# A change to a kernel

A Trainium2 kernel in Tile. Each change is traced through the code before it is run; then its result is given, and at the end why.

## The inputs

The reference program's inputs, by name, type and shape:

~~~text
x: float32 [16, 1024, 256]
adj: int32 [1024, 1024]
L0_gnn_W: float32 [256, 256]
L0_gnn_a: float32 [128]
L1_gnn_W: float32 [256, 256]
L1_gnn_a: float32 [512, 1]
L2_gnn_W: float32 [256, 256]
L2_gnn_a: float32 [4, 128]
L3_gnn_W: float32 [256, 256]
L3_gnn_a: float32 [512, 1]
~~~

## The kernel

This version passes the check below.

~~~python
import math
from contextlib import ExitStack
import concourse.bass as bass
import concourse.tile as tile
from concourse import mybir
from concourse._compat import with_exitstack
from concourse.masks import make_identity
F32 = mybir.dt.float32
BF16 = mybir.dt.bfloat16
I32 = mybir.dt.int32
U8 = mybir.dt.uint8
U16 = mybir.dt.uint16
AF = mybir.ActivationFunctionType
ALU = mybir.AluOpType
AX = mybir.AxisListType
PSUM = bass.MemoryType.PSUM
P = 128
EPS = 1e-5
SHIFT = 60.0
STREAMS = 4
WBUFS = 17
HBUFS = 5
FOUR = (-8, -8, -5, 0, 2, 1, 4, 5, 5, 5, 5, 3, 4.5, 5, 5, 5, 5, 6, 8, 8, 10)
SHORT = (-4, -4, -4, 0, 2, 1, 4, 5, 5, 5, 5, 3, 4.5, 5, 5, 5, 5, 6, 8, 8, 10)
ONE = (2, 2, 2, 3, 4, 3, 5, 7, 7, 7, 7, 4, 7, 8, 8, 8, 8, 8, 11, 11, 12)
SOON = (0, 0, 0, 1, 2, 1, 3, 4, 4, 5, 5, 2, 5, 6, 6, 7, 7, 7, 8, 8, 10)
FIRST = (-4, -4, -4, -2, -0.9, -1, -1, -0.8, -0.8, -0.8, -0.8, 0, 0, 1, 1, 1, 1, 1, 2, 2, 4)
TIGHT = (4, 4, 4, 5, 6, 5, 7, 8, 8, 8, 8, 6, 8, 9, 9, 9, 9, 9, 10, 10, 12)
LATE = (0, 0, 0, 1, 2, 1, 3, 4, 4, 4, 4, 2, 4, 5, 5, 5, 5, 5, 6, 6, 8)
LAYERS = [
    (4, 0.2, 0, 0),
    (1, 0.2, 0, 0),
    (4, 0.2, 128, 1),
    (1, 0.01, 0, 1),
]
@with_exitstack
def kernel_body(ctx: ExitStack, tc: tile.TileContext, x, adj, ws, avs, out):
    nc = tc.nc
    B, N, F = x.shape
    C = N // P
    K = F // P
    HALF = C // 2
    const = ctx.enter_context(tc.tile_pool(name="const", bufs=1))
    ident = const.tile([P, P], F32, name="ident")
    make_identity(nc, ident)
    neghalf = const.tile([P, C], F32, name="neghalf")
    nc.gpsimd.memset(neghalf, -0.5)
    half1 = const.tile([P, 1], F32, name="half1")
    nc.gpsimd.memset(half1, 0.5)
    ones = const.tile([P, P], F32, name="ones")
    nc.gpsimd.memset(ones, 1.0)
    identb = const.tile([P, P], BF16, name="identb")
    masks = [const.tile([P, C, N], U8, name=f"mask{i}") for i in range(2)]
    wx = []
    for l, (H, _, _, _) in enumerate(LAYERS):
        wx.append(const.tile([P, K, F + 2 * H], F32, name=f"wx{l}"))
    nbias = [const.tile([P, 1], F32, name=f"nbias{l}") for l in range(len(LAYERS))]
    rbias = [const.tile([P, 1], F32, name=f"rbias{l}") for l in range(len(LAYERS))]
    cbias = [const.tile([P, 1], F32, name=f"cbias{l}") for l in range(len(LAYERS))]
    shift60 = const.tile([P, 1], F32, name="shift60")
    nc.gpsimd.memset(shift60, SHIFT)
    warm = const.tile([P, 1], F32, name="warm")
    xpool = ctx.enter_context(tc.tile_pool(name="xpool", bufs=STREAMS))
    prep = ctx.enter_context(tc.tile_pool(name="prep", bufs=2))
    small = ctx.enter_context(tc.tile_pool(name="small", bufs=4))
    work = ctx.enter_context(tc.tile_pool(name="work", bufs=2))
    ps_g = ctx.enter_context(tc.tile_pool(name="ps_g", bufs=2, space=PSUM))
    ps = ctx.enter_context(tc.tile_pool(name="ps", bufs=4, space=PSUM))
    dram = ctx.enter_context(tc.tile_pool(name="dram", bufs=4, space=bass.MemoryType.DRAM))
    L = len(LAYERS)
    steps = order_of_steps(B, L)
    xs = {}
    state = [dict() for _ in steps]
    def bank(*shape):
        t = ps.tile([P, 512], F32, name="bank")
        n = math.prod(shape)
        if len(shape) == 1:
            return t[:, 0:n]
        names = "abc"[:len(shape)]
        return t[:, 0:n].rearrange(f"p ({' '.join(names)}) -> p {' '.join(names)}",
                                   **dict(zip(names, shape)))
    def heads_of(t, H):
        return t[..., 0:F + H].rearrange("p c (h d) -> p c h d", h=H)
    def load_weights(l, queue=nc.sync):
        H = LAYERS[l][0]
        for k in range(K):
            queue.dma_start(out=heads_of(wx[l], H)[:, k, :, 0:F // H],
                            in_=ws[l][k * P:(k + 1) * P, :].rearrange("p (h d) -> p h d", h=H))
    def weight_columns(l):
        H, slope, hs, _ = LAYERS[l]
        D = F // H
        st = {}
        def vectors(queue=nc.sync):
            st["a"] = prep.tile([P, HALF, H, D], F32, name="e")
            queue.dma_start(
                out=st["a"][0:1, 2:4],
                in_=bass.AP(tensor=avs[l].tensor, offset=avs[l].offset,
                            ap=[[0, 1], [D, 2], [hs, H], [1, D]]))
        def spread():
            pa = bank(2, H, D)
            nc.tensor.matmul(pa.rearrange("p t h d -> p (t h d)"), lhsT=ones[0:1, :],
                             rhs=st["a"][0:1, 2:4].rearrange("p t h d -> p (t h d)"),
                             start=True, stop=True)
            nc.scalar.activation(st["a"][:, 0:2], pa, AF.Copy)
        def columns(ks=range(K)):
            for k in ks:
                for part in range(2):
                    prod = st["a"][:, 2 + part]
                    wk = heads_of(wx[l], H)[:, k]
                    nc.vector.tensor_mul(prod, wk[:, :, 0:D], st["a"][:, part])
                    nc.vector.tensor_reduce(
                        wk[:, :, D] if part else wx[l][:, k, F + H:F + 2 * H], prod, AX.X, ALU.add)
            if K - 1 not in ks:
                return
            st["sq"] = small.tile([P, K, H], F32, name="sq", bufs=1)
            wd = heads_of(wx[l], H)[:, :, :, D]
            nc.vector.tensor_tensor(st["sq"], wd, wd, op=ALU.mult)
        def bound():
            pn = bank(H)
            for k in range(K):
                nc.tensor.matmul(pn, lhsT=ones, rhs=st["sq"][:, k, :], start=(k == 0),
                                 stop=(k == K - 1))
            top = small.tile([P, 1], F32, name="top", bufs=1)
            nc.vector.tensor_reduce(top, pn, AX.X, ALU.max)
            nc.gpsimd.tensor_tensor(top, top, half1, op=ALU.pow)
            nc.gpsimd.tensor_scalar(cbias[l], top, 16.01, None, op0=ALU.mult)
            nc.gpsimd.tensor_scalar(nbias[l], top, -16.01 * slope, None, op0=ALU.mult)
            nc.gpsimd.tensor_scalar(rbias[l], top, -16.01 * (1.0 - slope), SHIFT,
                                    op0=ALU.mult, op1=ALU.add)
        return vectors, spread, columns, bound
    pairs = {}
    def mask_rows(c):
        st = {}
        def fetch_rows():
            st["raw"] = work.tile([P, N], I32, name="w", bufs=WBUFS)
            nc.sync.dma_start(out=st["raw"], in_=adj.rearrange("(p c) j -> p c j", p=P)[:, c])
        def sign():
            st["sgn"] = work.tile([P, 2, N], BF16, name="w", bufs=WBUFS)
            nc.vector.tensor_scalar(st["sgn"][:, 0], st["raw"], -1.0, 1.0, op0=ALU.max,
                                    op1=ALU.min)
        def turn():
            if c < HALF:
                if c % 2 == 0:
                    pairs[c // 2] = ps_g.tile([P, 2, C, P], BF16, name="g")
                pm = pairs[c // 2][:, c % 2]
            else:
                pm = ps.tile([P, C, P], BF16, name="bank")
            st["pm"] = pm
            sgn = st["sgn"][:, 0].rearrange("p (q c) -> p c q", c=C)
            for jc in range(C):
                nc.tensor.transpose(pm[:, jc, :], sgn[:, jc, :], identb)
        def positive():
            nc.vector.tensor_scalar(masks[0][:, :, c * P:(c + 1) * P], st["pm"], 0.0, None,
                                    op0=ALU.is_gt)
        def nonzero():
            nc.scalar.activation(masks[1][:, :, c * P:(c + 1) * P], st["pm"], AF.Square)
        return fetch_rows, sign, turn, positive, nonzero
    def load(b, parts=1):
        xs[b] = xpool.tile([P, C, F], F32, name="x")
        xb = x[b].rearrange("(p c) f -> p c f", p=P)
        for i in range(parts):
            q = slice(i * C // parts, (i + 1) * C // parts)
            nc.sync.dma_start(out=xs[b][:, q], in_=xb[:, q])
    def preparation(n):
        b, l = steps[n]
        H, slope, _, _ = LAYERS[l]
        D = F // H
        st = state[n]
        def stats(half):
            if half == 0:
                st["bn"] = small.tile([P, C, 6], F32, name="bn")
            bn = st["bn"]
            for c in range(half * HALF, (half + 1) * HALF):
                nc.vector.bn_stats(bn[:, c, :], xs[b][:, c, :])
            q = slice(half * HALF, (half + 1) * HALF)
            if n == 0:
                if half == 1:
                    combine_end(slice(0, HALF), nc.vector)
                combine(q, nc.vector)
            elif H == 1:
                combine(q, nc.gpsimd)
                combine_end(q, nc.gpsimd)
        def combine_all():
            if n == 0:
                combine_end(slice(HALF, C), nc.vector)
            elif H > 1:
                combine(slice(0, C), nc.gpsimd)
                combine_end(slice(0, C), nc.gpsimd)
        def combine(q, engine):
            bn = st["bn"]
            m0, s0, m1, s1 = (bn[:, q, i] for i in (1, 2, 4, 5))
            if q.start == 0:
                st["rstd"] = small.tile([P, C], F32, name="rstd")
                st["shift"] = small.tile([P, C], F32, name="shift")
                st["dev"] = small.tile([P, C], F32, name="dev")
            rstd, shift, dev = (st[i][:, q] for i in ("rstd", "shift", "dev"))
            engine.tensor_tensor(dev, m0, m1, op=ALU.subtract)
            engine.tensor_tensor(dev, dev, dev, op=ALU.mult)
            engine.tensor_scalar(dev, dev, 0.25, EPS, op0=ALU.mult, op1=ALU.add)
            engine.tensor_tensor(rstd, s0, s1, op=ALU.add)
            engine.tensor_scalar(rstd, rstd, 1.0 / F, None, op0=ALU.mult)
            engine.tensor_tensor(rstd, rstd, dev, op=ALU.add)
            nc.gpsimd.tensor_tensor(rstd, rstd, neghalf[:, q], op=ALU.pow)
            engine.tensor_tensor(shift, m0, m1, op=ALU.add)
        def combine_end(q, engine):
            rstd, shift = (st[i][:, q] for i in ("rstd", "shift"))
            engine.tensor_tensor(shift, shift, rstd, op=ALU.mult)
            engine.tensor_scalar(shift, shift, -0.5, None, op0=ALU.mult)
        def normalise(half):
            xn = st["xn", half] = prep.tile([P, K, HALF, P], F32, name="rows", bufs=HBUFS)
            for q in range(HALF):
                c = half * HALF + q
                nc.scalar.activation(xn[:, :, q, :],
                                     xs[b][:, c, :].rearrange("p (k i) -> p k i", k=K), AF.Relu,
                                     bias=st["shift"][:, c:c + 1], scale=st["rstd"][:, c:c + 1])
        def split(half):
            xn = st["xn", half].rearrange("p k q i -> p (k q i)").bitcast(U16)
            bits = prep.tile([P, 2, K * HALF * P], U16, name="rows", bufs=HBUFS)
            nc.scalar.activation(bits, xn.rearrange("p (n s) -> p s n", s=2), AF.Copy)
            st["turned", half] = prep.tile([P, 2, K * HALF, P], U16, name="rows", bufs=HBUFS)
            nc.sync.dma_start_transpose(
                out=st["turned", half].rearrange("p s n i -> p (s n) i"),
                in_=bits.rearrange("p s n -> p (s n)"))
        def merge(half):
            st["hT", half] = prep.tile([P, K, HALF * P], F32, name="rows", bufs=HBUFS)
            nc.scalar.activation(
                st["hT", half].rearrange("p k i -> p (k i)").bitcast(U16).rearrange(
                    "p (n s) -> p n s", s=2),
                st["turned", half].rearrange("p s n i -> p (n i) s"), AF.Copy)
        def transpose(half, k):
            if n > 1:
                (merge if k else split)(half)
                return
            if k == 0:
                st["hT", half] = prep.tile([P, K, HALF * P], F32, name="rows", bufs=HBUFS)
            pt = bank(HALF, P)
            for q in range(HALF):
                nc.tensor.transpose(pt[:, q, :], st["xn", half][:, k, q, :], ident)
            nc.scalar.activation(st["hT", half][:, k, :], pt.rearrange("p q i -> p (q i)"),
                                 AF.Copy)
        def project(c):
            if c == 0:
                st["whx"] = prep.tile([P, C, F + 2 * H], F32, name="whx", bufs=3)
                st["rcol"] = small.tile([P, C, H], F32, name="rcol")
            half, q = divmod(c, HALF)
            pw = bank(F + 2 * H)
            for k in range(K):
                nc.tensor.matmul(pw, lhsT=st["hT", half][:, k, q * P:(q + 1) * P],
                                 rhs=wx[l][:, k, :], start=(k == 0), stop=(k == K - 1))
            nc.scalar.activation(st["whx"][:, c, :], pw, AF.Copy)
            if q < HALF - 1:
                return
            s = slice(half * HALF, (half + 1) * HALF)
            wh = heads_of(st["whx"], H)[:, s]
            nc.scalar.activation(st["rcol"][:, s], wh[:, :, :, D], AF.Exp, bias=rbias[l],
                                 scale=1.0 - slope)
            nc.scalar.activation(wh[:, :, :, D], wh[:, :, :, D], AF.Exp, bias=nbias[l],
                                 scale=slope)
            nc.gpsimd.tensor_tensor(wh[:, :, :, 0:D], wh[:, :, :, 0:D],
                                    wh[:, :, :, D:D + 1].to_broadcast([P, HALF, H, D]),
                                    op=ALU.mult)
        def factors():
            gcol = st["gcol"] = small.tile([P, C, H], F32, name="gcol")
            nc.scalar.activation(gcol, st["whx"][:, :, F + H:F + 2 * H], AF.Relu, bias=cbias[l])
            nc.scalar.activation(gcol, gcol, AF.Exp, bias=shift60, scale=-(1.0 - slope))
        def rows():
            pt = bank(P)[0:C * H]
            nc.tensor.transpose(pt, st["gcol"].rearrange("p c h -> p (c h)"), ident)
            gT = small.tile([C * H, P], F32, name="gT", bufs=2)
            nc.scalar.activation(gT, pt, AF.Copy)
            st["grow"] = dram.tile([H, C, P], F32, name="grow")
            nc.sync.dma_start(out=st["grow"].rearrange("h c i -> c h i"), in_=gT)
        out = [lambda: stats(0), lambda: stats(1), combine_all, lambda: normalise(0), lambda: normalise(1)]
        for half in range(2):
            out += [lambda half=half, k=k: transpose(half, k) for k in range(K)]
            out += [lambda c=c: project(c) for c in range(half * HALF, (half + 1) * HALF)]
        out += [factors, rows, lambda: fetch_heads(n + 1), lambda: None]
        return [(at, piece) for at, piece in zip(agenda_of[n], out, strict=True)]
    def fetch(n, h):
        if n == 0 and h == 0:
            return
        gs = state[n]["gs", h] = work.tile([P, N], F32, name="gs", bufs=2)
        nc.sync.dma_start(out=gs, in_=state[n]["grow"][h].rearrange("c i -> (c i)")
                          .partition_broadcast(P))
    def broadcast(n, h):
        g = state[n]["g", h] = ps_g.tile([P, N], F32, name="g")
        if n == 0 and h == 0:
            for c in range(C):
                nc.tensor.transpose(g[:, c * P:(c + 1) * P],
                                    state[n]["gcol"][:, c, h:h + 1].to_broadcast([P, P]), ident)
            return
        nc.scalar.activation(g, state[n]["gs", h], AF.Copy)
    def weights(n, h, jc):
        w = state[n]["w", h, jc] = work.tile([P, N], F32, name="w", bufs=WBUFS)
        nc.vector.scalar_tensor_tensor(w, state[n]["g", h], state[n]["rcol"][:, jc, h:h + 1],
                                       masks[LAYERS[steps[n][1]][3]][:, jc, :],
                                       op0=ALU.max, op1=ALU.mult)
    def aggregate(n, h, i0, per):
        H = LAYERS[steps[n][1]][0]
        D = F // H
        st = state[n]
        if h == 0 and i0 == 0:
            st["y"] = work.tile([P, C, H, D + 1], F32, name="y")
        acc = bank(per, D + 1)
        cols = P // 2 if H > 1 else P
        for q in range(per):
            for jc in range(C):
                for o in range((i0 + q) * P, (i0 + q + 1) * P, cols):
                    nc.tensor.matmul(acc[o % P:o % P + cols, q, :],
                                     lhsT=st["w", h, jc][:, o:o + cols],
                                     rhs=st["whx"][:, jc, h * (D + 1):(h + 1) * (D + 1)], start=(jc == 0),
                                     stop=(jc == C - 1))
        if n == len(steps) - 1:
            b = steps[n][0]
            y = st["y"][:, i0, 0, 0:D]
            r = small.tile([P, 1], F32, name="rlast")
            nc.vector.reciprocal(r, acc[:, 0, D:D + 1])
            nc.vector.tensor_scalar(y, acc[:, 0, 0:D], r, 0.0, op0=ALU.mult, op1=ALU.max)
            nc.vector.tensor_add(xs[b][:, i0, :], xs[b][:, i0, :], y)
            nc.sync.dma_start(out=out[b].rearrange("(p c) f -> p c f", p=P)[:, i0],
                              in_=xs[b][:, i0, :])
            return
        nc.scalar.activation(st["y"][:, i0:i0 + per, h, :], acc, AF.Copy)
    def slack(n):
        return LAYERS[steps[n + 1][1]][0] == 1
    def finish(n):
        b, l = steps[n]
        H = LAYERS[l][0]
        D = F // H
        st = state[n]
        def views(half):
            s = slice(half * HALF, (half + 1) * HALF)
            return (xs[b][:, s, :].rearrange("p c (h d) -> p (c h) d", h=H),
                    st["y"][:, s, :, 0:D].rearrange("p c h d -> p (c h) d"),
                    st["r"][:, s, :].rearrange("p c h -> p (c h)"))
        def divide():
            st["r"] = small.tile([P, C, H], F32, name="r")
            nc.vector.reciprocal(st["r"], st["y"][:, :, :, D])
        def scaled(half):
            xh, yh, r = views(half)
            rb = r[:, :, None].to_broadcast([P, HALF * H, D])
            if l < L - 1:
                e = st["e", half] = prep.tile([P, HALF * H, D], F32, name="e")
                if H > 1 and slack(n):
                    nc.vector.scalar_tensor_tensor(e, yh, 0.0, rb, op0=ALU.min, op1=ALU.mult)
            nc.gpsimd.tensor_tensor(yh, yh, rb, op=ALU.mult)
            if l < L - 1 and not (H > 1 and slack(n)):
                nc.gpsimd.tensor_scalar(e, yh, 0.0, -3.0e38, op0=ALU.min, op1=ALU.max)
        def exponential(half):
            if l < L - 1:
                nc.scalar.activation(st["e", half], st["e", half], AF.Exp)
        def add(half):
            xh, yh, r = views(half)
            if l < L - 1:
                e = st["e", half]
                nc.vector.scalar_tensor_tensor(e, e, -1.0, yh, op0=ALU.add, op1=ALU.max)
                nc.gpsimd.tensor_add(xh, xh, e)
                return
            nc.vector.scalar_tensor_tensor(xh, yh, 0.0, xh, op0=ALU.max, op1=ALU.add)
        def store(half):
            nc.sync.dma_start(
                out=out[b].rearrange("(p c) f -> p c f", p=P)[:, half * HALF:(half + 1) * HALF],
                in_=xs[b][:, half * HALF:(half + 1) * HALF, :])
            if half == 1 and b + STREAMS < B:
                load(b + STREAMS)
        at = (0, 0, 0, 0, 1, 1, 1) if slack(n) and H > 1 else (0, 0, 1, 1, 2, 2, 3)
        return list(zip(at, (divide, lambda: scaled(0), lambda: scaled(1), lambda: exponential(0),
                             lambda: exponential(1), lambda: add(0), lambda: add(1)))) + (
                    [(4, lambda: store(0)), (4, lambda: store(1))] if l == L - 1 else [])
    def groups(n):
        if LAYERS[steps[n][1]][0] == 1:
            return [(0, i, 1) for i in range(C)]
        return [(h, i, HALF) for h in range(LAYERS[steps[n][1]][0]) for i in (0, HALF)]
    tiles = [(n, h, jc) for n, (b, l) in enumerate(steps) for h in range(LAYERS[l][0])
             for jc in range(C)]
    place = {t: i for i, t in enumerate(tiles)}
    done = {"tiles": 0, "g": 0, "gs": 0, "rows": 0, "free": 0, "prepared": 0}
    agenda = []
    def prepare(upto):
        while agenda and agenda[0][0] <= upto:
            _, n, piece, last = agenda.pop(0)
            piece()
            if last:
                done["prepared"] = n + 1
    def plan(n):
        new = preparation(n)
        agenda.extend((at, n, piece, i == len(new) - 1) for i, (at, piece) in enumerate(new))
        agenda.sort(key=lambda a: a[:2])
    def fetch_heads(below=0):
        done["rows"] = max(done["rows"], below)
        while done["gs"] < min(done["g"] + 2 * C, len(tiles)):
            n, h, _ = tiles[done["gs"]]
            if n >= done["rows"]:
                break
            fetch(n, h)
            done["gs"] += C
    def emit_heads(i):
        while done["g"] <= min(i + C // 2, done["tiles"] + C, len(tiles) - 1):
            n, h, _ = tiles[done["g"]]
            if n >= done["prepared"]:
                break
            broadcast(n, h)
            done["g"] += C
            fetch_heads()
    def emit_tiles(upto, must=False):
        while done["tiles"] < min(upto, len(tiles)):
            i = done["tiles"]
            if i == done["g"] and tiles[i][0] >= done["prepared"] and must:
                prepare(max(a[0] for a in agenda if a[1] == tiles[i][0]))
            emit_heads(i)
            if i >= done["g"]:
                return
            weights(*tiles[i])
            done["tiles"] += 1
    last, agenda_of = {}, []
    for n, (b, l) in enumerate(steps):
        free = -99
        if b % STREAMS in last:
            over = last[b % STREAMS] + 1
            free = 8 * over + (8 if l == 0 else 2 if LAYERS[steps[over][1]][0] == 1 else 4)
        last[b % STREAMS] = n
        start = 8 * (n - 2)
        kind = ONE if LAYERS[l][0] == 1 else SOON if n < 5 else FOUR
        if kind is FOUR and free > start + kind[0]:
            kind = SHORT
        if kind is ONE and free > start + kind[0]:
            kind = TIGHT
        if free > start + kind[0]:
            kind = LATE
            start = max(free, agenda_of[-1][0] + 5, start - LATE[7])
        agenda_of.append([start + k for k in kind] if n > 1 else FIRST)
        if n > 2:
            assert agenda_of[n][7] >= 8 * (n - 2)
            assert agenda_of[n][3] >= agenda_of[n - 1][12]
    ending = []
    later = {}
    with tc.manual_schedule():
        blocks = [mask_rows(c) for c in range(C)]
        layer = [weight_columns(l) for l in range(L)]
        layer[0][0](nc.scalar)
        load(0, 2)
        load_weights(0)
        for c in range(C):
            blocks[c][0]()
        load(1)
        load_weights(1)
        for i in range(2, STREAMS):
            load(i)
        nc.scalar.activation(warm, half1, AF.Exp)
        nc.vector.tensor_copy(identb, ident)
        layer[0][1]()
        first = [piece for _, piece in preparation(0)]
        order = (
            [first[0], first[1], first[3], lambda: layer[0][2](range(1)), first[2],
             lambda: layer[0][2](range(1, K)), first[5], first[6], first[4], layer[0][3]]
            + [blocks[c][1] for c in range(4)]
            + [first[7], first[8], blocks[0][2], blocks[4][1], blocks[5][1], blocks[0][3],
               first[9], first[10], blocks[1][2], blocks[6][1], blocks[7][1], blocks[1][3],
               first[11], first[12], blocks[2][2], blocks[0][4],
               lambda: prepare(-4), first[13], first[14], blocks[1][4], blocks[2][3],
               blocks[3][2], first[15], first[16], blocks[3][3]]
            + [first[17], blocks[4][2], first[18], first[19], lambda: emit_heads(0),
               blocks[5][2], blocks[6][2], blocks[4][3], blocks[4][4], blocks[5][3], blocks[5][4],
               blocks[6][3], blocks[7][2], blocks[2][4], blocks[3][4], blocks[7][3],
               lambda: prepare(-2), blocks[6][4], lambda: prepare(-1), blocks[7][4]])
        plan(1)
        planned = 2
        done["prepared"] = 1
        for piece in order:
            piece()
        emit_tiles(C, must=True)
        prepare(-0.5)
        for i in range(2, STREAMS):
            load_weights(i)
        for l, at in ((1, 1), (2, 8 * 3 + 3), (3, 8 * 5 + 3)):
            for i, piece in zip((0, 1, 2, 8), layer[l]):
                later[at + i] = piece
        for n in range(len(steps)):
            for k, (h, i0, per) in enumerate(groups(n)):
                while planned < len(steps) and min(
                        a[0] for a in agenda_of[planned:planned + 2]) <= 8 * n + k:
                    plan(planned)
                    planned += 1
                emit_tiles(place[n, h, C - 1] + 1, must=True)
                aggregate(n, h, i0, per)
                if i0 + per == C:
                    done["free"] = place[n, h, C - 1] + 1
                while ending and ending[0][0] <= k:
                    ending.pop(0)[1]()
                upto = min(done["tiles"] + (6 if per > 1 else 3), done["free"] + WBUFS)
                emit_heads(upto - 1)
                if 8 * n + k in later:
                    later[8 * n + k]()
                prepare(8 * n + k)
                emit_tiles(upto)
            for _, piece in ending:
                piece()
            ending = finish(n) if n < len(steps) - 1 else []
def order_of_steps(B, L):
    depth = B // STREAMS * L
    one = [[(k // L * STREAMS + s, k % L) for k in range(depth)] for s in range(STREAMS)]
    turns = [0, 1, 2, 0, 3, 1, 2] + [0, 3, 1, 0, 2, 1, 3, 2] * (depth // 2 - 2)
    turns += [0, 3, 1, 0, 2, 3, 1, 2, 3]
    return [one[s].pop(0) for s in turns]
_OUT = ((16, 1024, 256), "float32")
def kernel(**inputs):
    import numpy as np
    import concourse.bacc as bacc
    from concourse.bass_utils import run_bass_kernel_spmd
    nc = bacc.Bacc("TRN2", target_bir_lowering=False, num_devices=1)
    arrays, aps = {}, {}
    for name, a in inputs.items():
        a = np.ascontiguousarray(a)
        arrays[f"in_{name}"] = a
        aps[name] = nc.dram_tensor(f"in_{name}", a.shape, mybir.dt.from_np(a.dtype),
                                   kind="ExternalInput").ap()
    out = nc.dram_tensor("out_0", _OUT[0], mybir.dt.from_np(np.dtype(_OUT[1])),
                         kind="ExternalOutput").ap()
    with tile.TileContext(nc) as tc:
        kernel_body(tc, aps["x"], aps["adj"], [aps[f"L{l}_gnn_W"] for l in range(4)],
                         [aps[f"L{l}_gnn_a"] for l in range(4)], out)
    r = run_bass_kernel_spmd(nc, [arrays], core_ids=[0])
    return r.results[0]["out_0"]
~~~

## The check

Each version is built for the chip and then run in the instruction-level simulator with its race detector on. The run must end, and the outputs must be finite and agree with the reference within bounds. A version can fail by a data race, a semaphore race, a deadlock, NaN or inf, wrong values, a read of memory that it has not written, or a refusal by the build. The simulator fills memory that was never written with NaN and refuses most reads of bytes that still belong to an earlier tile. Tile gives a tile its slot at its first write; tiles of one tag take their slots in the order in which the code first writes them, while other ready work may be reordered; a deadlock over slots is found when the kernel is built.

## Change 1, to the kernel above

~~~diff
--- before.py
+++ after.py
@@ -290,11 +290,15 @@
                                     state[n]["gcol"][:, c, h:h + 1].to_broadcast([P, P]), ident)
             return
         nc.scalar.activation(g, state[n]["gs", h], AF.Copy)
+    def shares(n):
+        return LAYERS[steps[n][1]][0] > 1 and n < 3
     def weights(n, h, jc):
         w = state[n]["w", h, jc] = work.tile([P, N], F32, name="w", bufs=WBUFS)
-        nc.vector.scalar_tensor_tensor(w, state[n]["g", h], state[n]["rcol"][:, jc, h:h + 1],
-                                       masks[LAYERS[steps[n][1]][3]][:, jc, :],
-                                       op0=ALU.max, op1=ALU.mult)
+        pool = shares(n) and h > (n == 0) - 1 and jc % 4 == 3
+        engine, g = (nc.gpsimd, "gs") if pool else (nc.vector, "g")
+        engine.scalar_tensor_tensor(w, state[n][g, h], state[n]["rcol"][:, jc, h:h + 1],
+                                    masks[LAYERS[steps[n][1]][3]][:, jc, :],
+                                    op0=ALU.max, op1=ALU.mult)
     def aggregate(n, h, i0, per):
         H = LAYERS[steps[n][1]][0]
         D = F // H
~~~

### Trace

1. Hunk by hunk. `shares(n)` is true for H > 1 and n < 3; `turns` begins 0,1,2,0, so steps 0, 1, 2 all run layer 0 with H=4. In `weights`, jc=3 and 7 move to `nc.gpsimd` for every head except step 0's head 0, and they read `gs` (SBUF, tag "gs", bufs=2) instead of `g` (PSUM). The "w" tag, masks and rcol are unchanged in shape.

2. Operands. Does the Pool touch PSUM? No: gs, rcol, mask and w are all SBUF, and rcol[:, jc, h:h+1] is [P,1]. gs holds the same row that `nc.scalar.activation(g, state[n]["gs", h], AF.Copy)` copies, so values agree. The Trainium skill does not say that this opcode is refused on the Pool.

3. Names. `fetch(0, 0)` returns without a gs. The test `h > (n == 0) - 1` needs exact evaluation: for n=0 it is h > 0; for n=1 it is h > -1. The missing tile is therefore never read.

4. Lifetime of gs. Number heads 0..11 over steps 0..2. `broadcast` of head k is followed by `fetch_heads`, which fetches head k+2 into head k's slot. Formerly broadcast was the last reader. Now Pool tiles 8k+3 and 8k+7 read it too, and they come later in the code. The fetch on `nc.sync` must wait for them, together with every DMA behind it. Does any Pool work ahead of tile 8k+7 need one of those DMAs?

5. First trips. Head 1 is broadcast at i=4, and the head 3 fetch then waits for Pool tile 15. At position 0, tiles reach 14; at position 1, upto=20 emits tile 15. The layer-1 vectors and step 2's first transposing DMA queue behind the fetch, but their consumers come later. No cycle here. The broadcast of head k+2 requires done ≥ 8k+8, so that edge alone is safe.

6. Positions 2 to 5. `fetch_heads(2)` issues heads 4 and 5; head 5 needs tile 31. Step 2's second split DMA sits behind it, with its merge at 5. Tile 31 is emitted at position 4, before that merge. This also closes.

7. Step 3 is (b=0, l=1), H=1. `over`=1, free=8+4=12, start=8; ONE gives 10 < 12, so TIGHT is taken, and 12 is not above 12. Its agenda: split half 0 at 13, merge at 15, projects c=0..3 all at 16.

8. Tiles in step 1 (positions 8 to 15): upto is 49, 55, 57, 63, 65, 71, 73, 79. At position 13, `emit_heads(70)` tests 72 <= min(74, 73): head 9 is broadcast, g=80, and gs goes 88 to 96, fetching head 11. That takes head 9's slot, so it needs Pool tiles 75 and 79. `prepare(13)` then issues step 3's `nc.sync.dma_start_transpose`, behind that fetch on the same queue.

9. Position 15 emits tiles 73..78, including 75 but not 79. `prepare(15)` has already put `merge(0)` on ScalarE, waiting for the transposed data.

10. Position 16 (n=2, k=0): the must call wants 72 tiles, which exist. upto=min(85, 64+17)=81. `prepare(8 * n + k)` comes before `emit_tiles(upto)`. It runs project c=0..3; at c=3 it puts `nc.gpsimd.tensor_tensor(wh[:, :, :, 0:D], ...)` on the Pool. Only afterwards is tile 79 put on the Pool.

11. Cycle: Pool multiply of step 3 needs ScalarE's whx copy, which needs the PE projection, then hT from merge(0), then the transposing DMA. That DMA is behind the head 11 fetch, which waits for head 9's gs release, which needs Pool tile 79 behind the multiply. Could another slot break it? gs has only two; head 10 holds the other, and tags are first written in code order. The Trainium skill (GPSIMD Engine Reference) allows each Q7 core to start the next instruction once its share is done, but that does not let tile 79 pass a multiply which has not started.

12. Is code order kept? The body is under `tc.manual_schedule()`, whose internals are not printed. If it kept a strict global order, the head 3 fetch would already find no free slot. If it keeps per-engine order, step 11 closes the ring. Only free reordering across the Pool or sync queue would escape.

13. The w slots are not the obstacle: tile 79 needs tile 62's slot, and head 7's aggregates precede it. Shared Pool/VectorE ports cost time only.

14. Forecast: values and operands look sound, but the gs slot is demanded before its late Pool readers are issued. A slot deadlock is expected, most likely found at build; a refusal of the Pool opcode is the lesser risk.

Verdict before the run: it deadlocks (chance of passing: 12 in 100).

### Result

The version was refused by the build.

~~~text
ValueError: I-601: Engine Pool is invalid for TensorScalarPtr instruction. Must be DVE. A scalar_tensor_tensor runs only on the Vector engine (DVE), and the compiler refuses the program. Use nc.vector.scalar_tensor_tensor
  line 524, in kernel: kernel_body(tc, aps["x"], aps["adj"], [aps[f"L{l}_gnn_W"] for l in range(4)],
  line 499, in kernel_body: emit_tiles(upto)
  line 417, in emit_tiles: weights(*tiles[i])
  line 299, in weights: engine.scalar_tensor_tensor(w, state[n][g, h], state[n]["rcol"][:, jc, h:h + 1],
~~~

## Trying a fix

Message I-601 refuses Pool for the instruction that `scalar_tensor_tensor` builds; only DVE may run it. With `pool` true, `engine` becomes `nc.gpsimd`, first for step 0, head 1, jc=3, which is tile 11; the call at line 299 then stops the build. The changed engine choice sets it off. The repair must keep these tiles on Pool with another instruction: two `tensor_tensor` calls, a maximum with `rcol` broadcast and a product with the mask. Broadcast operands already occur on Pool in `project`. The ring of steps 8 to 11 would remain behind this refusal, since head 11 takes the slot of head 9 before tile 79 is issued. Each fetch must follow the last Pool reader of its slot, so `fetch_heads` has to wait and `emit_heads` to retry it.

~~~diff
--- before.py
+++ after.py
@@ -296,8 +296,12 @@
         w = state[n]["w", h, jc] = work.tile([P, N], F32, name="w", bufs=WBUFS)
         pool = shares(n) and h > (n == 0) - 1 and jc % 4 == 3
-        engine, g = (nc.gpsimd, "gs") if pool else (nc.vector, "g")
-        engine.scalar_tensor_tensor(w, state[n][g, h], state[n]["rcol"][:, jc, h:h + 1],
-                                    masks[LAYERS[steps[n][1]][3]][:, jc, :],
-                                    op0=ALU.max, op1=ALU.mult)
+        rc = state[n]["rcol"][:, jc, h:h + 1]
+        mask = masks[LAYERS[steps[n][1]][3]][:, jc, :]
+        if pool:
+            nc.gpsimd.tensor_tensor(w, state[n]["gs", h], rc.to_broadcast([P, N]), op=ALU.max)
+            nc.gpsimd.tensor_tensor(w, w, mask, op=ALU.mult)
+            return
+        nc.vector.scalar_tensor_tensor(w, state[n]["g", h], rc, mask,
+                                       op0=ALU.max, op1=ALU.mult)
     def aggregate(n, h, i0, per):
         H = LAYERS[steps[n][1]][0]
@@ -397,7 +401,11 @@
             if n >= done["rows"]:
                 break
+            if (done["gs"] >= 3 * C and shares(tiles[done["gs"] - 2 * C][0])
+                    and done["tiles"] < done["gs"] - C):
+                break
             fetch(n, h)
             done["gs"] += C
     def emit_heads(i):
+        fetch_heads()
         while done["g"] <= min(i + C // 2, done["tiles"] + C, len(tiles) - 1):
             n, h, _ = tiles[done["g"]]
~~~

Pool now gets only `tensor_tensor`, and head 11 is fetched once 80 tiles exist, after tile 79. A broadcast already requires `done["g"] <= done["tiles"] + C`, exactly what its delayed fetch needs, so no `gs` key is missing. Both Pool calls work inside `w`, so no space is added. What remains is whether the build takes a Pool maximum and a product with a U8 operand, and whether the new Pool order closes some other ring. Chance of passing: 79 in 100.

The patched version was refused by the build.

~~~text
AssertionError: tensor_tensor on nc.gpsimd: max with in0 dt.float32, in1 dt.float32 and out dt.float32 has no Pool-engine datapath: with a floating-point out the Pool engine runs only pow, or add, subtract and mult on floating-point inputs (neuron-cc: NCC_IBIR766 "the Pool engine only supports pow/add/subtract/mult for float TensorTensor", or NCC_IXCG966 / NCC_IXCG083 when in0 is a 32- or 64-bit integer); use nc.vector.tensor_tensor
  line 532, in kernel: kernel_body(tc, aps["x"], aps["adj"], [aps[f"L{l}_gnn_W"] for l in range(4)],
  line 507, in kernel_body: emit_tiles(upto)
  line 425, in emit_tiles: weights(*tiles[i])
  line 301, in weights: nc.gpsimd.tensor_tensor(w, state[n]["gs", h], rc.to_broadcast([P, N]), op=ALU.max)
~~~

### A second try, on top of the first

The run shows that the first patch fell short: the refused opcode is gone, but its replacement at line 301 asks Pool for a `tensor_tensor` maximum with float output. The message allows there only pow, or add, subtract and mult on floating-point inputs. The next line, whose mask operand is U8, was not reached. The message stops before any slot check, so the fetch edits remain untested. For tile 11 the maximum can be rebuilt as rcol plus max(gs - rcol, 0): subtract, an immediate `tensor_scalar` maximum as the Pool line in `scaled` uses, and add. The mask becomes float first, by a copy into `w`. The maximum then needs its own space; one [P, P] constant tile, used per block of 128 columns, supplies it with all the arithmetic kept on Pool.

~~~diff
--- before.py
+++ after.py
@@ -61,4 +61,5 @@
     nc.gpsimd.memset(shift60, SHIFT)
     warm = const.tile([P, 1], F32, name="warm")
+    part = const.tile([P, P], F32, name="part")
     xpool = ctx.enter_context(tc.tile_pool(name="xpool", bufs=STREAMS))
     prep = ctx.enter_context(tc.tile_pool(name="prep", bufs=2))
@@ -299,6 +300,11 @@
         mask = masks[LAYERS[steps[n][1]][3]][:, jc, :]
         if pool:
-            nc.gpsimd.tensor_tensor(w, state[n]["gs", h], rc.to_broadcast([P, N]), op=ALU.max)
-            nc.gpsimd.tensor_tensor(w, w, mask, op=ALU.mult)
+            nc.gpsimd.tensor_copy(w, mask)
+            rb = rc.to_broadcast([P, P])
+            for o in range(0, N, P):
+                nc.gpsimd.tensor_tensor(part, state[n]["gs", h][:, o:o + P], rb, op=ALU.subtract)
+                nc.gpsimd.tensor_scalar(part, part, 0.0, None, op0=ALU.max)
+                nc.gpsimd.tensor_tensor(part, part, rb, op=ALU.add)
+                nc.gpsimd.tensor_tensor(w[:, o:o + P], w[:, o:o + P], part, op=ALU.mult)
             return
         nc.vector.scalar_tensor_tensor(w, state[n]["g", h], rc, mask,
~~~

All Pool `tensor_tensor` calls now use float inputs and a permitted operation. Where rcol is larger the result is exactly rcol; elsewhere only fp32 rounding is added. The new tile takes 512 bytes per partition, against roughly 1.3 KiB estimated free of 208 KiB. The converting U8 copy on Pool, that space estimate and the untested fetch order are the remaining risks, but each later fetch follows its Pool readers. Chance of passing: 77 in 100.

The patched version passed the check.

The run confirms that the build takes the Pool copy from U8, the float arithmetic and the 512 added bytes, and that the outputs agree within bounds; the patched version was not run on a chip. The fault is cured with the chosen tiles still on Pool. Given up are the early `gs` fetches, now held in code until the slot's Pool readers are issued. No run tested that wait alone, so the ring it guards against is not proven.

## Why change 1 failed

Two rules of the build decide the case. The engine is part of an instruction's legality: the fused `scalar_tensor_tensor` exists for the Vector engine alone. The message that refused the first try gives the other: a Pool `tensor_tensor` with float output takes pow, or add, subtract and mult on floating-point inputs. Before the change both were kept: each weight tile was made by `nc.vector.scalar_tensor_tensor`, and the Pool's `tensor_tensor` calls used only such operations.

On a chip. The build refuses this version, so no program exists and nothing reaches a chip.

The trace in hindsight. Step 2 went wrong. It checked where gs, rcol, mask and w live, then let the opcode pass with nothing shown that allows it on the Pool. Step 14 did name an opcode refusal, but only as the lesser risk.

The printed kernel gave a warning: every `scalar_tensor_tensor` in it is `nc.vector`, even in `scaled` and `add`, whose neighbouring work is `nc.gpsimd.tensor_tensor`, `nc.gpsimd.tensor_scalar` and `nc.gpsimd.tensor_add`. That does not prove the rule, but it called for a higher rank. The same reading would have warned about the first try: no Pool `tensor_tensor` in the kernel takes a maximum.

The counts of steps 8 and 10 hold on recount. The slot cycle of step 11 was never put to a run: the first two builds stopped at a Pool instruction in `weights`, and the patched version already held the later fetches back. Its pass therefore neither confirms nor refutes the forecast deadlock.

To carry over. When a change moves a compute call to another engine, check that this exact instruction, with its operation and dtypes, is allowed there before tracing slots and order. Legal operand memories and other Pool calls nearby do not establish it, either for `scalar_tensor_tensor` or for a `tensor_tensor` maximum.
